# Transformer block: two attentions and two block-quantized feed-forward passes

A Trainium2 kernel in Tile, and a series of changes to it. Each change is traced through the code, then its result is given.

The kernel works on groups of 128 positions by S = 4 rows (`GT = S * P` fills the 512 columns of a PSUM tile), and `attention_a_sums` first gathers global sums and prepares the weights. The main loop is a software pipeline: step `j` runs the `ffn` tiles `(1, j, s)` and `(2, j - 3, s)` and, spread between them, `pieces` of `attention_a(j + 2)`, `ffn_in(1, j + 1)`, `ffn_in(2, j - 2)` and `attention_b(j - 1)`. Each `ffn` returns its `project_out`, which waits in `pending` and is traced one tile later; it adds to `xj` and, in the first pass, writes the statistics for `attention_b`. TensorE fills PSUM tiles of tags "mm", "tp" and "side", while VectorE, ScalarE and GpSimd normalize, quantize and evacuate. Dependencies follow the order in which the code is traced, and each tag's slots are handed out at first write.

## The inputs

The reference program's inputs, by name, type and shape:

~~~text
L0_attn_a_x: float32 [4, 2048, 256]
L0_attn_a_Wq: float32 [256, 256]
L0_attn_a_bq: float32 [256]
L0_attn_a_Wk: float32 [256, 256]
L0_attn_a_bk: float32 [256]
L0_attn_a_Wv: float32 [256, 256]
L0_attn_a_bv: float32 [256]
L0_attn_a_weights: float32 [16, 16, 16]
L0_attn_b_Wq_w: float32 [256, 256]
L0_attn_b_Wq_b: float32 [256]
L0_attn_b_Wk_w: float32 [256, 256]
L0_attn_b_Wk_b: float32 [256]
L0_attn_b_Wv_w: float32 [256, 256]
L0_attn_b_Wv_b: float32 [256]
L0_attn_b_Wo_w: float32 [256, 256]
L0_attn_b_Wo_b: float32 [256]
L0_attn_b_Ww_w: float32 [16, 256]
L0_attn_b_Ww_b: float32 [16]
L0_attn_b_Wr_w: float32 [16, 256]
L0_attn_b_Wr_b: float32 [16]
L0_ffn_w_gate: float32 [704, 256]
L0_ffn_w_up: float32 [704, 256]
L0_ffn_w_down: float32 [256, 704]
~~~

## The kernel

This version passes the check below.

~~~python
import math
from contextlib import ExitStack
import concourse.bass as bass
import concourse.tile as tile
from concourse import mybir
from concourse.masks import make_identity
from concourse._compat import with_exitstack
F32 = mybir.dt.float32
I32 = mybir.dt.int32
AF = mybir.ActivationFunctionType
ALU = mybir.AluOpType
AX = mybir.AxisListType
PSUM = bass.MemoryType.PSUM
P = 128
D = 256
NH = 16
HD = 16
BLK = 16
FF = 704
HF = FF // 2
HC = [(0, 128), (128, 128), (256, 96)]
HP = 384
LN_EPS = 1e-5
EXP_BITS = 0x7F800000
MAGIC = 1.5 * 2.0**22
BELOW = 1.0 - 2.0**-21
def blocks(ap, n=BLK):
    return ap.rearrange("p (g e) -> p g e", e=n)
def over_blocks(ap, n=BLK):
    return ap.unsqueeze(2).to_broadcast([ap.shape[0], ap.shape[1], n])
@with_exitstack
def kernel_body(
    ctx: ExitStack,
    tc: tile.TileContext,
    x: bass.AP,
    a_wqT: bass.AP,
    a_wkT: bass.AP,
    a_wvT: bass.AP,
    a_wq: bass.AP,
    a_wk: bass.AP,
    a_bq: bass.AP,
    a_bk: bass.AP,
    a_bv: bass.AP,
    a_mapT: bass.AP,
    b_wqT: bass.AP,
    b_wkT: bass.AP,
    b_wvT: bass.AP,
    b_wwT: bass.AP,
    b_wrT: bass.AP,
    b_woT: bass.AP,
    b_bq: bass.AP,
    b_bk: bass.AP,
    b_bv: bass.AP,
    b_bw: bass.AP,
    b_br: bass.AP,
    b_bo: bass.AP,
    w_gate: bass.AP,
    w_up: bass.AP,
    w_down: bass.AP,
    out: bass.AP,
):
    nc = tc.nc
    S, NB, _ = x.shape
    NJ = NB // P
    GT = S * P
    KC = D // P
    NV = D + 2 * NH
    wp = ctx.enter_context(tc.tile_pool(name="w", bufs=1))
    xp = ctx.enter_context(tc.tile_pool(name="x", bufs=8))
    small = ctx.enter_context(tc.tile_pool(name="small", bufs=4))
    fp = ctx.enter_context(tc.tile_pool(name="f", bufs=2))
    ps = ctx.enter_context(tc.tile_pool(name="ps", bufs=2, space=PSUM))
    def one(shape, name, pool=wp, dtype=F32):
        return pool.tile(shape, dtype, tag=name, name=name)
    def ps_mm(name):
        return ps.tile([P, 512], F32, tag="mm", name=name, bufs=4)
    def ps_tp(name):
        return ps.tile([P, 512], F32, tag="tp", name=name, bufs=2)
    def ps_side(name):
        return ps.tile([P, 512], F32, tag="side", name=name, bufs=2)
    def group_tile(name):
        return fp.tile([P, S, D], F32, tag="tok", name=name, bufs=4)
    def turned_tile(name):
        return fp.tile([P, KC, GT], F32, tag="turned", name=name, bufs=6)
    ident = one([P, P], "ident")
    make_identity(nc, ident)
    nhalf = one([P, S], "nhalf")
    nc.gpsimd.memset(nhalf, -0.5)
    xj = {}
    def load_x(j, name):
        xj[j] = xp.tile([P, S, D], F32, tag="x", name=f"{name}{j}")
        nc.sync.dma_start(
            xj[j], x[:, j * P : (j + 1) * P, :].rearrange("s p d -> p s d")
        )
    def load_wT(dst, src):
        nc.scalar.dma_start(dst, src.rearrange("(c p) n -> p c n", p=P))
    def load_row(dst, src):
        nc.scalar.dma_start(dst, src.unsqueeze(0).to_broadcast([P, src.shape[0]]))
    wgT = one([P, KC, FF], "wgT")
    wuT = one([P, KC, FF], "wuT")
    wdT = one([P, 6, D], "wdT")
    wvz = one([P, KC, 2 * D], "wvz")
    bvz = one([P, 2 * D], "bvz")
    wqkB = one([P, KC, 2 * D], "wqkB")
    wvgB = one([P, KC, NV], "wvgB")
    woB = one([P, KC, D], "woB")
    bqkB = one([P, 2 * D], "bqkB")
    bvgB = one([P, NV], "bvgB")
    boB = one([P, D], "boB")
    lb = one([P, 1], "lb")
    hqs = [one([P, 2, HP], f"hq{i}", fp) for i in range(3)]
    for hq in hqs:
        nc.gpsimd.memset(hq[:, :, HF:], 0.0)
    norms = {}
    def new_norm(key, pool=small, bufs=6):
        kw = dict(bufs=bufs) if pool is small else {}
        tag = "" if pool is small else f"{key[0]}{key[1]}"
        mv = pool.tile([P, S, 2], F32, tag="mv" + tag, name=f"mv_{key[0]}{key[1]}", **kw)
        rstd = pool.tile([P, S], F32, tag="rstd" + tag, name=f"rstd_{key[0]}{key[1]}", **kw)
        norms[key] = mv, rstd
    def take_stats(key, xs, s):
        bn = small.tile([P, 6], F32, tag="bn", name=f"bn_{key[0]}{key[1]}_{s}")
        nc.vector.bn_stats(bn, xs)
        nc.vector.bn_aggr(norms[key][0][:, s, :], bn)
    def take_rstd(key):
        mv, y = norms[key]
        v = small.tile([P, S], F32, tag="vare", name=f"vare_{key[0]}{key[1]}")
        t = small.tile([P, S], F32, tag="newt", name=f"newt_{key[0]}{key[1]}")
        nc.gpsimd.tensor_scalar(v, mv[:, :, 1], 1.0, LN_EPS, ALU.mult, ALU.add)
        nc.gpsimd.tensor_tensor(y, v, nhalf, ALU.pow)
        nc.gpsimd.tensor_mul(t, y, y)
        nc.gpsimd.tensor_mul(t, t, v)
        nc.gpsimd.tensor_scalar(t, t, -0.5, 1.5, ALU.mult, ALU.add)
        nc.gpsimd.tensor_mul(y, y, t)
    def normalize(dst, key, j):
        mv, rstd = norms[key]
        for s in range(S):
            nc.vector.tensor_scalar(
                dst[:, s, :],
                xj[j][:, s, :],
                mv[:, s, 0:1],
                rstd[:, s : s + 1],
                ALU.subtract,
                ALU.mult,
            )
    def transpose_group(dst, src, name):
        for c in range(KC):
            tp = ps_tp(f"{name}_{c}")
            for s in range(S):
                nc.tensor.transpose(
                    tp[:, s * P : (s + 1) * P], src[:, s, c * P : (c + 1) * P], ident
                )
            nc.scalar.copy(dst[:, c, :], tp)
    def quantize(pool, src, dst, p, n, name, wide=1024):
        g = n // BLK
        amax = pool.tile([P, wide // BLK], F32, tag="amax", name=f"amax_{name}")[:p, :g]
        sc = pool.tile([P, wide // BLK], F32, tag="sc", name=f"sc_{name}")[:p, :g]
        rs = pool.tile([P, wide // BLK], F32, tag="rs", name=f"rs_{name}")[:p, :g]
        a = pool.tile([P, wide], F32, tag="qa", name=f"qa_{name}")[:p, :n]
        m = pool.tile([P, wide], F32, tag="qm", name=f"qm_{name}")[:p, :n]
        nc.vector.tensor_reduce(
            amax, blocks(src), AX.X, ALU.max, apply_absolute_value=True
        )
        nc.vector.tensor_scalar(sc, amax, 1.0 / 6.0, 1e-12, ALU.mult, ALU.max)
        nc.vector.reciprocal(rs, sc)
        nc.vector.scalar_tensor_tensor(
            blocks(a), blocks(src), BELOW, over_blocks(rs), ALU.mult, ALU.mult
        )
        nc.vector.tensor_scalar(
            m.bitcast(I32), a.bitcast(I32), EXP_BITS, None, ALU.bitwise_and
        )
        nc.vector.tensor_scalar(m, m, 1.0, MAGIC, ALU.max, ALU.mult)
        nc.vector.tensor_add(a, a, m)
        nc.vector.tensor_sub(a, a, m)
        scb = over_blocks(sc)
        a = blocks(a)
        if len(dst.shape) == 4:
            a = a.rearrange("p (h g) e -> p h g e", h=dst.shape[1])
            scb = scb.rearrange("p (h g) e -> p h g e", h=dst.shape[1])
        nc.gpsimd.tensor_mul(dst, a, scb)
    def prepare_ffn(pool):
        R = FF // 8
        for w, wT, name in ((w_gate, wgT, "g"), (w_up, wuT, "u")):
            for i in range(4):
                raw = pool.tile([P, FF], F32, tag="wraw", name=f"w{name}{i}")[:R, : 2 * D]
                nc.gpsimd.dma_start(
                    raw.rearrange("p (t k) -> p t k", t=2),
                    w[2 * R * i : 2 * R * (i + 1), :].rearrange("(t p) k -> p t k", p=R),
                )
                wq = pool.tile([P, FF], F32, tag="wq", name=f"wq{name}{i}")[:R, : 2 * D]
                quantize(fp, raw, blocks(wq), R, 2 * D, f"w{name}{i}")
                tp = ps_tp(f"tpw{name}{i}")
                for c in range(KC):
                    for t in range(2):
                        nc.tensor.transpose(
                            tp[:, (2 * c + t) * R : (2 * c + t + 1) * R],
                            wq[:, t * D + c * P : t * D + (c + 1) * P],
                            ident[:R, :R],
                        )
                nc.scalar.copy(
                    wT[:, :, 2 * R * i : 2 * R * (i + 1)],
                    tp[:, : 4 * R].rearrange("p (c n) -> p c n", c=2),
                )
        for i in range(2):
            raw = pool.tile([P, FF], F32, tag="wraw", name=f"wd{i}")
            nc.gpsimd.dma_start(raw, w_down[i * P : (i + 1) * P, :])
            wq = pool.tile([P, FF], F32, tag="wq", name=f"wqd{i}")
            quantize(fp, raw, blocks(wq), P, FF, f"wd{i}")
            for h in range(2):
                tp = ps_tp(f"tpwd{i}{h}")
                for c, (at, n) in enumerate(HC):
                    nc.tensor.transpose(
                        tp[:n, c * P : (c + 1) * P],
                        wq[:, h * HF + at : h * HF + at + n],
                        ident,
                    )
                nc.scalar.copy(
                    wdT[:, 3 * h : 3 * h + 2, i * P : (i + 1) * P],
                    tp[:, : 2 * P].rearrange("p (c n) -> p c n", c=2),
                )
                n = HC[2][1]
                nc.scalar.copy(
                    wdT[:n, 3 * h + 2, i * P : (i + 1) * P], tp[:n, 2 * P : 3 * P]
                )
    def attention_a_sums():
        with tc.tile_pool(name="a1", bufs=1) as ap1:
            wqkA = one([P, KC, 2 * D], "wqkA", ap1)
            for j in range(NJ):
                load_x(j, "xa")
                if j == 0:
                    load_wT(wqkA[:, :, :D], a_wqT)
                    load_wT(wqkA[:, :, D:], a_wkT)
            bcol = one([P, 4], "bcol", ap1)
            nc.scalar.dma_start(bcol[:, 0:2], a_bq.rearrange("(c p) -> p c", p=P))
            nc.scalar.dma_start(bcol[:, 2:4], a_bk.rearrange("(c p) -> p c", p=P))
            wnat = one([P, 2, KC, D], "wnat", ap1)
            load_wT(wnat[:, 0], a_wq)
            load_wT(wnat[:, 1], a_wk)
            mapT = one([P, KC, P], "mapT", ap1)
            nc.gpsimd.memset(mapT, 0.0)
            for h in range(NH):
                o = (h % 8) * HD
                nc.gpsimd.dma_start(mapT[o : o + HD, h // 8, o : o + HD], a_mapT[h])
            load_wT(wvz[:, :, :D], a_wvT)
            load_row(bvz[:, :D], a_bv)
            load_wT(wqkB[:, :, :D], b_wqT)
            load_wT(wqkB[:, :, D:], b_wkT)
            load_wT(wvgB[:, :, :D], b_wvT)
            load_wT(wvgB[:, :, D : D + NH], b_wwT)
            load_wT(wvgB[:, :, D + NH :], b_wrT)
            load_wT(woB, b_woT)
            load_row(bqkB[:, :D], b_bq)
            load_row(bqkB[:, D:], b_bk)
            load_row(bvgB[:, :D], b_bv)
            load_row(bvgB[:, D : D + NH], b_bw)
            load_row(bvgB[:, D + NH :], b_br)
            load_row(boB, b_bo)
            ones = one([P, P], "ones", ap1)
            nc.gpsimd.memset(ones, 1.0)
            grow = one([P, 2 * D], "grow", ap1)
            load_row(grow[:, :D], a_bq)
            load_row(grow[:, D:], a_bk)
            xna = [one([P, S, D + 1], f"xna{i}", ap1) for i in range(2)]
            for t in xna:
                nc.gpsimd.memset(t[:, :, D:], 1.0)
            gram = [ps_side(f"gram{c}") for c in range(KC)]
            for j in range(NJ):
                new_norm(("a", j), wp)
                for s in range(S):
                    take_stats(("a", j), xj[j][:, s, :], s)
                take_rstd(("a", j))
                xn = xna[j % 2]
                normalize(xn[:, :, :D], ("a", j), j)
                for s in range(S):
                    edge = dict(start=(j + s == 0), stop=(j == NJ - 1 and s == S - 1))
                    for c in range(KC):
                        nc.tensor.matmul(
                            gram[c][:, : D + 1 - c * P],
                            xn[:, s, c * P : (c + 1) * P],
                            xn[:, s, c * P :],
                            **edge,
                        )
            prepare_ffn(ap1)
            g00 = one([P, P], "g00", ap1)
            nc.vector.tensor_copy(g00, gram[0][:, :P])
            g01 = one([P, P], "g01", ap1)
            nc.vector.tensor_scalar_mul(g01, gram[0][:, P:D], 2.0)
            g11 = one([P, P], "g11", ap1)
            nc.vector.tensor_copy(g11, gram[1][:, :P])
            sums = one([P, KC], "sums", ap1)
            nc.vector.tensor_scalar_mul(sums[:, 0:1], gram[0][:, D : D + 1], 2.0)
            nc.vector.tensor_scalar_mul(sums[:, 1:2], gram[1][:, P : P + 1], 2.0)
            prod = one([P, KC, 2 * D], "prod", ap1)
            for c in range(KC):
                mm = ps_mm(f"gw{c}")
                if c == 0:
                    nc.tensor.matmul(mm, g00, wqkA[:, 0, :], start=True, stop=True)
                else:
                    nc.tensor.matmul(mm, g01, wqkA[:, 0, :], start=True, stop=False)
                    nc.tensor.matmul(mm, g11, wqkA[:, 1, :], start=False, stop=True)
                nc.vector.scalar_tensor_tensor(
                    prod[:, c, :], grow, sums[:, c : c + 1], mm, ALU.mult, ALU.add
                )
            nc.vector.tensor_mul(prod, prod, wqkA)
            part = one([P, 2], "part", ap1)
            nc.vector.tensor_reduce(
                part, prod.rearrange("p c (t m) -> p t c m", t=2), AX.XY, ALU.add
            )
            tot = ps_mm("tot")
            nc.tensor.matmul(tot[:, 0:2], ones, part, start=True, stop=True)
            nc.vector.tensor_mul(grow, grow, grow)
            ssq = one([P, 2], "ssq", ap1)
            nc.vector.tensor_reduce(
                ssq, grow.rearrange("p (t m) -> p t m", t=2), AX.X, ALU.add
            )
            nc.vector.scalar_tensor_tensor(
                ssq, ssq, float(NJ * S * P), tot[:, 0:2], ALU.mult, ALU.add
            )
            rn = one([P, 2], "rn", ap1)
            nc.scalar.activation(rn, ssq, AF.Sqrt)
            nc.vector.reciprocal(rn, rn)
            nc.vector.tensor_mul(ssq, ssq, rn)
            nc.vector.tensor_mul(ssq, ssq, rn)
            nc.vector.tensor_reduce(lb, ssq, AX.X, ALU.add)
            nc.vector.tensor_scalar(
                lb, lb, -0.5, -math.log(HD), ALU.mult, ALU.add
            )
            bmat = one([P, 4, P], "bmat", ap1)
            nc.vector.tensor_copy(bmat, bcol.unsqueeze(2).to_broadcast([P, 4, P]))
            def fold(dst, lhs):
                for t in range(2):
                    mm = ps_mm(f"fold{t}")
                    for c in range(KC):
                        nc.tensor.matmul(
                            mm[:, c * P : (c + 1) * P],
                            lhs(t, c),
                            mapT[:, c, :],
                            start=True,
                            stop=True,
                        )
                    if t == 0:
                        nc.vector.tensor_scalar_mul(dst, mm[:, :D], rn[:, 0:1])
                    else:
                        nc.vector.scalar_tensor_tensor(
                            dst, mm[:, :D], rn[:, 1:2], dst, ALU.mult, ALU.add
                        )
            for e in range(KC):
                fold(wvz[:, e, D:], lambda t, c: wnat[:, t, c, e * P : (e + 1) * P])
            fold(bvz[:, D:], lambda t, c: bmat[:, 2 * t + c, :])
    def attention_a(j):
        xnT = turned_tile(f"xnT{j}")
        def begin():
            load_x(j, "x")
            xn = group_tile(f"xnA{j}")
            normalize(xn, ("a", j), j)
            transpose_group(xnT, xn, f"tpA{j}")
            new_norm(("f1", j))
        def half(h):
            vz = fp.tile([P, 2, 2 * D], F32, tag="vz", name=f"vz{j}_{h}")
            for i in range(2):
                s = 2 * h + i
                mm = ps_side(f"vzp{j}_{s}")
                for c in range(KC):
                    nc.tensor.matmul(
                        mm,
                        xnT[:, c, s * P : (s + 1) * P],
                        wvz[:, c, :],
                        start=(c == 0),
                        stop=(c == KC - 1),
                    )
                nc.vector.tensor_add(vz[:, i, :], mm, bvz)
            e = fp.tile([P, 2, D], F32, tag="e", name=f"e{j}_{h}")
            nc.scalar.activation(e, vz[:, :, D:], AF.Exp, bias=lb)
            st = small.tile([P, 2 * NH], F32, tag="st", name=f"st{j}_{h}")
            nc.vector.tensor_reduce(
                st, e.rearrange("p i (n m) -> p (i n) m", m=HD), AX.X, ALU.add
            )
            rst = small.tile([P, 2 * NH], F32, tag="rst", name=f"rst{j}_{h}")
            nc.vector.reciprocal(rst, st)
            def by_head(ap):
                return ap.rearrange("p i (n m) -> p i n m", m=HD)
            def heads(ap):
                return over_blocks(ap).rearrange("p (i n) m -> p i n m", i=2)
            nc.gpsimd.tensor_mul(by_head(e), by_head(vz[:, :, :D]), heads(st))
            nc.gpsimd.tensor_mul(by_head(e), by_head(e), heads(rst))
            xs = xj[j][:, 2 * h : 2 * h + 2, :]
            nc.vector.tensor_add(xs, xs, e)
            for i in range(2):
                take_stats(("f1", j), xj[j][:, 2 * h + i, :], 2 * h + i)
        return [begin, lambda: half(0), lambda: half(1)]
    xqT = {}
    def ffn_in(k, j):
        key = (f"f{k}", j)
        def begin():
            take_rstd(key)
            xn = group_tile(f"xn{k}_{j}")
            normalize(xn, key, j)
            xq = group_tile(f"xq{k}_{j}")
            quantize(
                fp,
                xn.rearrange("p s d -> p (s d)"),
                blocks(xq.rearrange("p s d -> p (s d)")),
                P,
                S * D,
                f"x{k}_{j}",
            )
            xqT[key] = turned_tile(f"xqT{k}_{j}")
            transpose_group(xqT[key], xq, f"tpF{k}_{j}")
            if k == 1:
                new_norm(("b", j))
        return [begin]
    n_hidden = [0]
    def ffn(k, j, s):
        key = (f"f{k}", j)
        tag = f"{k}_{j}_{s}"
        hq = hqs[n_hidden[0] % 3]
        n_hidden[0] += 1
        h = fp.tile([P, FF], F32, tag="h", name=f"h{tag}")
        for half in range(2):
            cols = slice(half * HF, (half + 1) * HF)
            g = ps_mm(f"g{tag}_{half}")
            u = ps_mm(f"u{tag}_{half}")
            for c in range(KC):
                lhs = xqT[key][:, c, s * P : (s + 1) * P]
                edge = dict(start=(c == 0), stop=(c == KC - 1))
                nc.tensor.matmul(g[:, :HF], lhs, wgT[:, c, cols], **edge)
                nc.tensor.matmul(u[:, :HF], lhs, wuT[:, c, cols], **edge)
            sil = fp.tile([P, HF], F32, tag="sil", name=f"sil{tag}_{half}")
            nc.scalar.activation(sil, g[:, :HF], AF.Silu)
            nc.vector.tensor_mul(h[:, cols], sil, u[:, :HF])
        quantize(
            fp,
            h,
            hq[:, :, :HF].rearrange("p h (g e) -> p h g e", e=BLK),
            P,
            FF,
            f"h{tag}",
        )
        def project_out():
            hqT = fp.tile([P, 6, P], F32, tag="hqT", name=f"hqT{tag}")
            for half in range(2):
                tp = ps_tp(f"tph{tag}_{half}")
                for c in range(3):
                    nc.tensor.transpose(
                        tp[:, c * P : (c + 1) * P],
                        hq[:, half, c * P : (c + 1) * P],
                        ident,
                    )
                nc.scalar.copy(
                    hqT[:, 3 * half : 3 * half + 3, :],
                    tp[:, :HP].rearrange("p (c n) -> p c n", c=3),
                )
            o = ps_side(f"o{tag}")
            for i in range(6):
                n = HC[i % 3][1]
                nc.tensor.matmul(
                    o[:, :D], hqT[:n, i, :], wdT[:n, i, :], start=(i == 0), stop=(i == 5)
                )
            xs = xj[j][:, s, :]
            nc.vector.tensor_add(xs, xs, o[:, :D])
            if k == 2:
                nc.sync.dma_start(out[s, j * P : (j + 1) * P, :], xs)
            else:
                take_stats(("b", j), xs, s)
        return project_out
    def attention_b(j):
        key = ("b", j)
        xT = {}
        def begin():
            take_rstd(key)
            xn = group_tile(f"xnB{j}")
            normalize(xn, key, j)
            nc.gpsimd.tensor_add(
                xj[j], xj[j], boB.unsqueeze(1).to_broadcast([P, S, D])
            )
            xT[0] = turned_tile(f"xTB{j}")
            transpose_group(xT[0], xn, f"tpB{j}")
            xT["qk"] = bp.tile([P, S, 2 * D], F32, tag="qk", name=f"qk{j}", bufs=1)
            xT["vg"] = bp.tile([P, S, NV], F32, tag="vg", name=f"vg{j}")
            new_norm(("f2", j))
        def project_in(s):
            a, b = ps_side(f"qkp{j}_{s}"), ps_side(f"vgp{j}_{s}")
            for m, w in ((a, wqkB), (b[:, :NV], wvgB)):
                for c in range(KC):
                    nc.tensor.matmul(
                        m,
                        xT[0][:, c, s * P : (s + 1) * P],
                        w[:, c, :],
                        start=(c == 0),
                        stop=(c == KC - 1),
                    )
            nc.vector.tensor_add(xT["qk"][:, s, :], a, bqkB)
            nc.vector.tensor_add(xT["vg"][:, s, :], b[:, :NV], bvgB)
        def norms_and_gates():
            q2 = xT["qk"].rearrange("p s f -> p (s f)")
            n2 = S * 2 * NH
            ss = bp.tile([P, n2], F32, tag="ss", name=f"ss{j}")
            for i in range(2):
                half = slice(i * S * D, (i + 1) * S * D)
                sq = bp.tile([P, S * D], F32, tag="pp", name=f"sqB{j}_{i}", bufs=3)
                nc.scalar.activation(sq, q2[:, half], AF.Square)
                nc.vector.tensor_reduce(
                    ss[:, i * n2 // 2 : (i + 1) * n2 // 2], blocks(sq), AX.X, ALU.add
                )
            nc.vector.tensor_scalar_max(ss, ss, 1e-24)
            rn = bp.tile([P, n2], F32, tag="rnB", name=f"rnB{j}")
            nc.scalar.activation(rn, ss, AF.Sqrt)
            nc.vector.reciprocal(rn, rn)
            nc.gpsimd.tensor_mul(blocks(q2), blocks(q2), over_blocks(rn))
            xT["gate"] = bp.tile([P, S, 2 * NH], F32, tag="gate", name=f"gate{j}")
            nc.scalar.activation(xT["gate"], xT["vg"][:, :, D:], AF.Sigmoid)
            xT["sc"] = bp.tile([P, S, S * NH], F32, tag="scB", name=f"scB{j}")
            xT["ob"] = group_tile(f"ob{j}")
        def scores(s):
            qk, sc, gate = xT["qk"], xT["sc"], xT["gate"]
            pr = bp.tile([P, S, D], F32, tag="pp", name=f"pr{j}_{s}", bufs=3)
            nc.vector.tensor_mul(
                pr, qk[:, s : s + 1, :D].to_broadcast([P, S, D]), qk[:, :, D:]
            )
            nc.vector.tensor_reduce(
                sc[:, s, :], pr.rearrange("p s (n e) -> p (s n) e", e=HD), AX.X, ALU.add
            )
            scs = sc[:, s, :].rearrange("p (t n) -> p t n", n=NH)
            nc.gpsimd.tensor_mul(scs, scs, gate[:, :, :NH])
            nc.gpsimd.tensor_mul(
                scs, scs, gate[:, s : s + 1, NH:].to_broadcast([P, S, NH])
            )
        def mix(s):
            pv = bp.tile([P, S, D], F32, tag="pp", name=f"pv{j}_{s}", bufs=3)
            nc.gpsimd.tensor_mul(
                pv.rearrange("p t (n e) -> p t n e", e=HD),
                xT["vg"][:, :, :D].rearrange("p t (n e) -> p t n e", e=HD),
                over_blocks(xT["sc"][:, s, :]).rearrange("p (t n) e -> p t n e", n=NH),
            )
            nc.vector.tensor_reduce(
                xT["ob"][:, s, :], pv.rearrange("p t f -> p f t"), AX.X, ALU.add
            )
        def project_out():
            oT = turned_tile(f"oT{j}")
            transpose_group(oT, xT["ob"], f"tpO{j}")
            for s in range(S):
                o = ps_side(f"oB{j}_{s}")
                for c in range(KC):
                    nc.tensor.matmul(
                        o[:, :D],
                        oT[:, c, s * P : (s + 1) * P],
                        woB[:, c, :],
                        start=(c == 0),
                        stop=(c == KC - 1),
                    )
                xs = xj[j][:, s, :]
                nc.vector.tensor_add(xs, xs, o[:, :D])
                take_stats(("f2", j), xs, s)
        return [
            begin,
            *(lambda s=s: project_in(s) for s in range(S)),
            norms_and_gates,
            *(lambda s=s: scores(s) for s in range(S)),
            *(lambda s=s: mix(s) for s in range(S)),
            project_out,
        ]
    pending = []
    attention_a_sums()
    bp = ctx.enter_context(tc.tile_pool(name="b", bufs=2))
    for j in range(-2, NJ + 3):
        sides = []
        for stage, i in (
            (attention_a, j + 2),
            (lambda i: ffn_in(1, i), j + 1),
            (lambda i: ffn_in(2, i), j - 2),
            (attention_b, j - 1),
        ):
            if 0 <= i < NJ:
                sides.append(stage(i))
        tiles = [
            (k, i, s)
            for s in range(S)
            for k, i in ((1, j), (2, j - 3))
            if 0 <= i < NJ
        ]
        pieces = [
            (n / len(side), piece) for side in sides for n, piece in enumerate(side)
        ]
        pieces.sort(key=lambda p: p[0])
        for t, tile_of in enumerate(tiles):
            rest = ffn(*tile_of)
            if pending:
                pending.pop()()
            pending.append(rest)
            while pieces and pieces[0][0] * len(tiles) <= t:
                pieces.pop(0)[1]()
        for _, piece in pieces:
            piece()
    pending.pop()()
_A, _B, _F = "L0_attn_a_", "L0_attn_b_", "L0_ffn_"
_INS = [
    (_A + "x", (0, 1, 2)),
    (_A + "Wq", (1, 0)),
    (_A + "Wk", (1, 0)),
    (_A + "Wv", (1, 0)),
    (_A + "Wq", (0, 1)),
    (_A + "Wk", (0, 1)),
    (_A + "bq", (0,)),
    (_A + "bk", (0,)),
    (_A + "bv", (0,)),
    (_A + "weights", (0, 2, 1)),
    (_B + "Wq_w", (1, 0)),
    (_B + "Wk_w", (1, 0)),
    (_B + "Wv_w", (1, 0)),
    (_B + "Ww_w", (1, 0)),
    (_B + "Wr_w", (1, 0)),
    (_B + "Wo_w", (1, 0)),
    (_B + "Wq_b", (0,)),
    (_B + "Wk_b", (0,)),
    (_B + "Wv_b", (0,)),
    (_B + "Ww_b", (0,)),
    (_B + "Wr_b", (0,)),
    (_B + "Wo_b", (0,)),
    (_F + "w_gate", (0, 1)),
    (_F + "w_up", (0, 1)),
    (_F + "w_down", (0, 1)),
]
def kernel(**inputs):
    import numpy as _np
    import concourse.bacc as _bacc
    import concourse.tile as _tile
    from concourse import mybir as _mybir
    from concourse.bass_utils import run_bass_kernel_spmd as _run
    nc = _bacc.Bacc("TRN2", target_bir_lowering=False, num_devices=1)
    arrays, args = {}, []
    for i, (name, axes) in enumerate(_INS):
        a = _np.ascontiguousarray(_np.transpose(_np.asarray(inputs[name]), axes))
        key = f"in_{i}_{name}_dram"
        arrays[key] = a
        args.append(
            nc.dram_tensor(key, a.shape, _mybir.dt.from_np(a.dtype), kind="ExternalInput").ap()
        )
    shape = _np.shape(inputs["L0_attn_a_x"])
    args.append(nc.dram_tensor("out_0_dram", shape, F32, kind="ExternalOutput").ap())
    with _tile.TileContext(nc) as tc:
        kernel_body(tc, *args)
    r = _run(nc, [arrays], core_ids=[0])
    return r.results[0]["out_0_dram"]
~~~

## The check

Each version is built for the chip and then run in the instruction-level simulator with its race detector on. The run must end, and the outputs must be finite and agree with the reference within bounds. A version can fail by a data race (a PSUM bank conflict among them), a semaphore race, a deadlock, NaN or inf, wrong values, a read of memory that it has not written, or a refusal by the build. The simulator fills memory that was never written with NaN and refuses most reads of bytes that still belong to an earlier tile. Tile gives a tile its slot at its first write; tiles of one tag take their slots in the order in which the code first writes them, while other ready work may be reordered; a deadlock over slots is found when the kernel is built.

## Change 1, to the kernel above

~~~diff
--- before.py
+++ after.py
@@ -475,7 +475,7 @@
             )
             xT[0] = turned_tile(f"xTB{j}")
             transpose_group(xT[0], xn, f"tpB{j}")
-            xT["qk"] = bp.tile([P, S, 2 * D], F32, tag="qk", name=f"qk{j}", bufs=1)
+            xT["qk"] = bp.tile([P, S, 2 * D], F32, tag="qk", name=f"qk{j}")
             xT["vg"] = bp.tile([P, S, NV], F32, tag="vg", name=f"vg{j}")
             new_norm(("f2", j))
         def project_in(s):
@@ -497,7 +497,7 @@
             ss = bp.tile([P, n2], F32, tag="ss", name=f"ss{j}")
             for i in range(2):
                 half = slice(i * S * D, (i + 1) * S * D)
-                sq = bp.tile([P, S * D], F32, tag="pp", name=f"sqB{j}_{i}", bufs=3)
+                sq = bp.tile([P, S * D], F32, tag="pp", name=f"sqB{j}_{i}", bufs=4)
                 nc.scalar.activation(sq, q2[:, half], AF.Square)
                 nc.vector.tensor_reduce(
                     ss[:, i * n2 // 2 : (i + 1) * n2 // 2], blocks(sq), AX.X, ALU.add
@@ -513,7 +513,7 @@
             xT["ob"] = group_tile(f"ob{j}")
         def scores(s):
             qk, sc, gate = xT["qk"], xT["sc"], xT["gate"]
-            pr = bp.tile([P, S, D], F32, tag="pp", name=f"pr{j}_{s}", bufs=3)
+            pr = bp.tile([P, S, D], F32, tag="pp", name=f"pr{j}_{s}", bufs=4)
             nc.vector.tensor_mul(
                 pr, qk[:, s : s + 1, :D].to_broadcast([P, S, D]), qk[:, :, D:]
             )
@@ -526,7 +526,7 @@
                 scs, scs, gate[:, s : s + 1, NH:].to_broadcast([P, S, NH])
             )
         def mix(s):
-            pv = bp.tile([P, S, D], F32, tag="pp", name=f"pv{j}_{s}", bufs=3)
+            pv = bp.tile([P, S, D], F32, tag="pp", name=f"pv{j}_{s}", bufs=4)
             nc.gpsimd.tensor_mul(
                 pv.rearrange("p t (n e) -> p t n e", e=HD),
                 xT["vg"][:, :, :D].rearrange("p t (n e) -> p t n e", e=HD),
@@ -584,11 +584,11 @@
         pieces.sort(key=lambda p: p[0])
         for t, tile_of in enumerate(tiles):
             rest = ffn(*tile_of)
+            while pieces and pieces[0][0] * len(tiles) <= t:
+                pieces.pop(0)[1]()
             if pending:
                 pending.pop()()
             pending.append(rest)
-            while pieces and pieces[0][0] * len(tiles) <= t:
-                pieces.pop(0)[1]()
         for _, piece in pieces:
             piece()
     pending.pop()()
~~~

The change gives `qk` the pool's default `bufs`, sets all three "pp" requests to `bufs=4`, and runs due `pieces` before the `pending` pop. Two things are to be checked: whether the last `project_out` of `ffn(1, j, s)` updates `xj[j]` and its statistics before `begin` of `attention_b(j)` reads them, and whether the enlarged `bp` fits in SBUF.

The last tile of step 0 is `(1, 0, 3)`, and its `project_out` is still in `pending` when step 1 starts. It holds `nc.vector.tensor_add(xs, xs, o[:, :D])` and `take_stats(("b", j), xs, s)` for s = 3. At t = 0 of step 1 the moved loop calls `begin` of `attention_b(0)` ahead of the pop, so `take_rstd` and `normalize` read row 3 before its writes. This is a fault, but it shows only when the instructions are simulated.

For room, per partition: `qk` takes 2 x 8 KiB, `vg` 2 x 4.5, "pp" 4 x 4, `ss`, `rnB` and `gate` 1 each, `scB` 2, which makes 46 KiB for `bp`. Pool "a1" is closed by then. Still open are `wp` with at least 35.9 KiB, `xp` with 8 x 4 = 32, `small` with 1.75 and `fp` with 101.75, together 171.4. The Trainium skill's page "SBUF — State Buffer" gives about 208 usable, so fewer than 37 remain for 46. Pools are placed at build time, so the build refuses `bp` before any value is read.

Verdict: the build refuses it.

Result: the version was refused by the build.

~~~text
ValueError: Not enough space for pool "b" with 46 kb per partition, max_allocated=0 in MemoryType.SB. There was 35.40625 kb per partition left
  Pool allocated at kernel.py:564
  line 641, in kernel: kernel_body(tc, *args)
~~~

## Change 2, to the kernel above

~~~diff
--- before.py
+++ after.py
@@ -587,8 +587,6 @@
             if pending:
                 pending.pop()()
             pending.append(rest)
-            while pieces and pieces[0][0] * len(tiles) <= t:
-                pieces.pop(0)[1]()
         for _, piece in pieces:
             piece()
     pending.pop()()
~~~

The change removes the loop that interleaves `pieces` with the `ffn` tiles, so all pieces of a step run after its tiles. Two things are to be checked: whether no piece reads `xj` or `norms` data that the `project_out` still in `pending` has yet to write, and whether the "turned", "tok" and "mv" slots suffice for the lifetimes in the new order.

The last entry of `tiles` in step `j` is `(1, j, 3)` until the second pass has tiles, then `(2, j - 3, 3)`. The `project_out` left in `pending` thus writes `xj[j]` and `norms[("b", j)]`, or `xj[j - 3]`. The pieces of step `j` handle groups `j + 2`, `j + 1`, `j - 2` and `j - 1`, none of which is `j` or `j - 3`. The first pop of step `j + 1` traces that writer before any piece there, `attention_b(j)` included, so each reader follows its writer.

`ffn` reads `xqT` in its own matmuls, so no "turned" tile is live after the tiles. The four `begin` pieces then write four, and `xnT` and `xTB` are read out before `oT` is written: four of 6 slots. For "tok", one `begin` holds at most `xn` and `xq`, and later only `ob` lives: two of 4. For "mv", the live keys during the tiles are f1 of `j + 1`, b of `j - 1` and `j`, and f2 of `j - 2`: four of 6. No first write waits for a later reader.

Verdict: it passes the check.

Result: the version passed the check.

## Change 3, to the kernel above

~~~diff
--- before.py
+++ after.py
@@ -475,7 +475,7 @@
             )
             xT[0] = turned_tile(f"xTB{j}")
             transpose_group(xT[0], xn, f"tpB{j}")
-            xT["qk"] = bp.tile([P, S, 2 * D], F32, tag="qk", name=f"qk{j}", bufs=1)
+            xT["qk"] = bp.tile([P, S, 2 * D], F32, tag="qk", name=f"qk{j}")
             xT["vg"] = bp.tile([P, S, NV], F32, tag="vg", name=f"vg{j}")
             new_norm(("f2", j))
         def project_in(s):
~~~

The change removes `bufs=1` from the `qk` tile in `attention_b`, so tag "qk" takes the default of two slots from `bp`. Two things are to be checked: whether the second `qk` slot fits in SBUF with the pools `wp`, `xp`, `small`, `fp` and `bp` open, and whether each group's `project_in` fills its whole `qk` tile before `norms_and_gates` reads it.

`bp` is opened with `bufs=2`, so `qk`, `[P, S, 2 * D]` in float32, takes two slots of 4 x 512 x 4 bytes, 16 KiB per partition. The rest of `bp` is `vg` 2 x 4.5, "pp" 3 x 4, `ss`, `rnB` and `gate` 1 each and `scB` 2, so the pool needs 42 KiB. Pool "a1" closed when `attention_a_sums` returned. The others stay open through `ctx`: `wp` holds at least 35.9 KiB, `xp` 8 x 4 = 32, `small` 1.75 and `fp` 101.75, of which "turned" takes 24, "tok" 16 and the three `hq` tags 18. That is 171.4 KiB. The Trainium skill's page "SBUF — State Buffer" gives about 208 usable, so fewer than 37 remain and 42 cannot be placed.

The filling of `qk` is sound. `project_in(s)` adds all 512 columns of row `s`, the four calls stand before `norms_and_gates` in the list, and the keys n/15 rise in list order, so every row is written before `sq` reads it. The build refuses pool `bp` for lack of room.

Verdict: the build refuses it.

Result: the version was refused by the build.

~~~text
ValueError: Not enough space for pool "b" with 42 kb per partition, max_allocated=0 in MemoryType.SB. There was 35.40625 kb per partition left
  Pool allocated at kernel.py:564
  line 641, in kernel: kernel_body(tc, *args)
~~~
